# A change to a kernel

A Trainium2 kernel in raw Bass. Each change is traced through the code before it is run; then its result is given, and at the end why.

## The inputs

From the reference program:

~~~python
kernel_name = 'mk_metaformer_d2_conv_nhwc128_r4_4540d4'
~~~

The reference program's inputs, by name, type and shape:

~~~text
x: float32 [16, 24, 24, 32]
L0_conv_Wf: float32 [32, 68]
L0_conv_bf: float32 [68]
L0_conv_k0: float32 [3, 3, 1, 32]
L0_conv_k1: float32 [5, 5, 1, 32]
L0_conv_k2: float32 [7, 7, 1, 32]
L0_conv_Wh: float32 [32, 32]
L0_conv_bh: float32 [32]
L0_conv_gamma: float32 [32]
L0_conv_beta: float32 [32]
L0_conv_Wp: float32 [32, 32]
L0_conv_bp: float32 [32]
L0_ffn_W: float32 [32, 32]
L0_ffn_V: float32 [32, 32]
L0_ffn_gamma: float32 [32]
L0_ffn_beta: float32 [32]
L1_conv_in_w: float32 [128, 32]
L1_conv_conv_w: float32 [64, 4]
L1_conv_conv_b: float32 [64]
L1_conv_x_w: float32 [34, 64]
L1_conv_dt_w: float32 [64, 2]
L1_conv_dt_b: float32 [64]
L1_conv_A_log: float32 [64, 16]
L1_conv_D: float32 [64]
L1_conv_out_w: float32 [32, 64]
L1_ffn_router_w: float32 [32, 8]
L1_ffn_router_b: float32 [8]
L1_ffn_expert_w: float32 [8, 32, 32]
L1_ffn_expert_b: float32 [8, 32]
~~~

## The kernel

This version passes the check below. Parts that the changes do not touch are left out, as marked.

~~~python
import numpy as np
import concourse.bass as bass
from concourse import mybir
from contextlib import ExitStack
B, H, W, C = 16, 24, 24, 32
L = H * W
HALF = L // 2
BLOCK = 144
BLOCKS = L // BLOCK
GROUPS = 4
J = B // GROUPS
N = J * L
LEVELS = 3
KS = [3, 5, 7]
KB = C // GROUPS
CP = C // 2
ROWS = GROUPS * H
# ... lines 18 to 24 stand in the diff
WARM = 40
SETS = 2
JS = J // SETS
GROUP = 4
DI, DS, DC = 64, 16, 4
# ... lines 30 to 33 left out
EX = 8
# ... lines 35 to 37 left out
RUN = HALF // 32
NT = L // 32 * J
MAIN = [("ident", 128), ("cent", 128), ("msel", 44), ("gavg", 128), ("fw", 128), ("vt", 128),
        ("xwd", 128), ("dtw", 128), ("bcw", 128), ("bsel", 2 * DS), ("inwx", DI), ("inwz", DI),
        ("convw", DC * DI), ("outw", 32), ("rw", GROUPS * EX), ("rb", EX),
# ... lines 43 to 49 stand in the diff
    for name, width in fields:
        out[name] = slice(at, at + width)
        at += width
    return out, at
MAIN_AT, MAIN_W = places(MAIN)
FRONT_AT, FRONT_W = places(FRONT)
MOE_AT, MOE_W = places(MOE)
def build_program(nc, x_in, main_in, front_in, rows_in, experts_in, toeplitz_in, out):
    f32, bf16, i32 = mybir.dt.float32, mybir.dt.bfloat16, mybir.dt.int32
    ALU, ACT, AX = mybir.AluOpType, mybir.ActivationFunctionType, mybir.AxisListType
    ctx = ExitStack()
    with ctx:
        def sb(name, shape, dt=f32):
            return ctx.enter_context(nc.sbuf_tensor(name, shape, dt))[:, :]
        def sem(name):
            return ctx.enter_context(nc.semaphore(name))
        PM = sb("main_params", [128, MAIN_W])
        EWB = sb("experts", [128, MOE_W])
        RSEL = sb("row_selectors", [128, BLOCKS * 128])
        IDLE = sb("idle", [128, BANK], bf16)
# ... lines 70 to 77 stand in the diff
        WDT = sb("w_dt", [128, 128])
        FLAG = sb("flag", [1, 1], i32)
        SEL = sb("selectors", [BR, DS * 128], bf16)
        NEGI = sb("neg_ident", [BR, BR], bf16)
        BCD = nc.dram_tensor("bc_rows", (B, 2, 2, DS, L), f32, kind="Internal").ap()
        BIG = sb("big", [128, 4 * T2])
        PS = ctx.enter_context(nc.psum_tensor("banks", [128, 8, BANK], f32))
        pos = [0]
        def big(cols):
            v = BIG[:, pos[0]:pos[0] + cols]
            pos[0] += cols
            assert pos[0] <= 4 * T2
            return v
        PF = big(FRONT_W)
        TW = big(TW_W)
# ... lines 93 to 105 stand in the diff
        STARTS = big(J * (CHUNKS - 1)).rearrange("p (j c) -> p j c", j=J)
        DIFF = big(J * (CHUNKS - 1)).rearrange("p (j c) -> p j c", j=J)
        SDIAG = big(128)
        pos[0] = 0
        XC = big(T2)
        GZ = big(T2)
        DT = [big(L) for _ in range(3)]
        DDIAG = big(128)
        CT = [big(2 * L) for _ in range(5)]
        BT = [big(L) for _ in range(3)]
        DECAY = [big(L) for _ in range(3)]
        DTX = [big(L) for _ in range(2)]
        SPLIT = [big(L // 2).bitcast(bf16)[0:BR, :] for _ in range(4)]
        STAGE = [big(L)[64:128, :] for _ in range(3)]
# ... lines 120 to 128 left out
        YC, YT = ([big(J * HALF) for _ in range(2)] for _ in range(2))
        assert pos[0] <= 2 * T2
        SQ = RING[:, 0:N]
        GLOBAL = RING[:, N:2 * N]
# ... lines 133 to 149 left out
        def fpar(name):
            return PF[:, FRONT_AT[name]]
        def epar(name):
            return EWB[:, MOE_AT[name]]
        def pair(p, rows=slice(0, 128)):
# ... lines 155 to 157 left out
        def img(t, j, rows=slice(0, 128)):
            return t[rows, j * L:(j + 1) * L].rearrange("p (a c) -> p a c", a=2)
        def pair_matmul(p, lhsT, rhs, at, rows=slice(0, 128), start=True, stop=True, again=False):
            for a in range(2):
                last = nc.tensor.matmul(PS[rows, 2 * p + a, 0:HALF], lhsT,
                                        rhs[:, bass.ds(at + a * HALF, HALF)], start=start, stop=stop,
                                        skip_group_check=again)
            return last
        x_loaded = [sem(f"x_loaded{a}") for a in range(2)]
        first_loaded = sem("first_loaded")
        main_loaded, front_loaded = sem("main_loaded"), sem("front_loaded")
        rows_loaded, experts_loaded = sem("rows_loaded"), sem("experts_loaded")
        consts_set = sem("consts_set")
# ... lines 171 to 178 stand in the diff
        glob_mask, gadd_mm, gadd_set, glob_added = sem("glob_mask"), sem("gadd_mm"), sem("gadd_set"), sem("glob_added")
        mod_mm, xo_set = sem("mod_mm"), sem("xo_set")
        wpg_set, bp_mm, bp_set = sem("wpg_set"), sem("bp_mm"), sem("bp_set")
        proj_mm, x1_set = sem("proj_mm"), sem("x1_set")
        wx_mm, wx_set, stats_set, stats_mm = sem("wx_mm"), sem("wx_set"), sem("stats_set"), sem("stats_mm")
# ... lines 184 to 201 left out
        weighted, y_added, gated_y = sem("weighted"), sem("y_added"), sem("gated_y")
        out_mm, x3_part, x3_set = sem("out_mm"), sem("x3_part"), sem("x3_set")
        lg_mm, lg_step, lg_sub, lg_exp, lg_second = (sem("lg_mm"), sem("lg_step"), sem("lg_sub"), sem("lg_exp"),
                                                     sem("lg_second"))
# ... lines 206 to 215 stand in the diff
            return t.rearrange("p (g y i) -> p g y i", g=GROUPS, y=H)[:, :, a * H // 2:(a + 1) * H // 2, :]
        def half_banks(kh, r):
            return PS[:, 4 * kh + 2 * r:4 * kh + 2 * r + 2, 0:2 * COLS].rearrange("p b (k c) -> p b k c", k=2)
        def half_cols(t, kh, r):
            return t.rearrange("p (h b k r c) -> p h r b k c", h=2, b=2, k=2, r=2)[:, kh, r]
        def offsets(l):
            r = KS[l] // 2
# ... lines 223 to 259 left out
        QUAD_OF = {user: k % 2 for k, user in enumerate(QUADS)}
        def first_chunk(k):
            return max(0, -(k // CHUNK))
        def at_step(t, k, shift=0, images=slice(0, J)):
            c0 = first_chunk(k)
# ... lines 265 to 275 left out
        def quad(q):
            return PS[:, 4 * q:4 * q + 4, 0:HALF]
        def halves(t, a):
            return t.rearrange("p (y c) -> p y c", y=J)[:, :, a * HALF:(a + 1) * HALF]
        def quad_bank(q):
            return lambda r: 4 * q + r
        def own(w):
            return lambda r: w[:, C * r:C * (r + 1)]
        def plain(t, a):
            return lambda rows, c: t[rows, c * L + a * HALF:c * L + (a + 1) * HALF]
        def strips(bank, weights, src, start, stop):
            for r in range(GROUPS):
                rows = slice(C * r, C * (r + 1))
                for c in range(GROUPS):
                    last = nc.tensor.matmul(PS[C * c:C * (c + 1), bank(r), 0:HALF], weights(r)[rows, :], src(rows, c),
                                            start=start, stop=stop)
            return last
        def keep_warm(times, cols=BANK, bank=2):
            for _ in range(times):
                nc.tensor.matmul(PS[:, bank, 0:cols], IDLE[:, 0:128], IDLE[:, 0:cols], start=True, stop=True)
        def ln_pe(pe, n, src, ready, turn=False, aside=None):
            for a in range(2):
                ready(a)
                if turn:
                    last = strips(quad_bank(a), own(par("cent")), plain(src, a), True, True)
                else:
                    for y in range(J):
                        last = nc.tensor.matmul(PS[:, 4 * a + y, 0:HALF], par("cent"),
                                                src[:, y * L + a * HALF:y * L + (a + 1) * HALF], start=True, stop=True)
                last.then_inc(ln_cent, 1)
            pe.wait_ge(ln_sq, 2 * n + 2)
            pe.wait_ge(ln_copy, 2 * n + 1)
            for q in range(BLOCKS):
                for y in range(J):
                    last = nc.tensor.matmul(PS[C * y:C * (y + 1), 0, 0:BLOCK], par("msel")[:, 12 - 4 * q:44 - 4 * q],
                                            SQ[:, y * L + q * BLOCK:y * L + (q + 1) * BLOCK],
                                            start=q == 0, stop=q == BLOCKS - 1)
            last.then_inc(ln_var, 1)
            if aside is not None:
                aside()
            keep_warm(6)
            if n == 0:
                pe.wait_ge(rows_loaded, 16)
            pe.wait_ge(ln_rstd, n + 1)
            pe.wait_ge(ln_copy, 2 * n + 2)
            for q in range(BLOCKS):
                for y in range(J):
                    rows = slice(C * y, C * (y + 1))
                    last = nc.tensor.matmul(PS[:, 4 * (q // 2) + y, q % 2 * BLOCK:(q % 2 + 1) * BLOCK],
                                            RSEL[rows, q * 128:(q + 1) * 128], STD[rows, :], start=True, stop=True)
                if q % 2 == 1:
                    last.then_inc(ln_back, 1)
        def bring_table(function, i):
            nc.scalar.activation(SPARE[:, i:i + 1], EPS[:, 0:1], function)
        def ln_act(act, n, eps):
            bring_table(ACT.Sqrt, n)
            for a in range(2):
                act.wait_ge(ln_cent, 2 * n + a + 1)
# ... lines 334 to 340 stand in the diff
            if aside is not None:
                aside()
            dve.wait_ge(ln_std, n + 1)
            nc.vector.reciprocal(STD, STD).then_inc(ln_rstd, 1)
# ... lines 345 to 350 stand in the diff
        @block.sync
        def _(sp):
            sp.dma_start(halves(X, 0), halves(x_in, 0)).then_inc(x_loaded[0], 16)
            first = MAIN_AT["msel"].stop
            sp.dma_start(PM[:, 0:first], main_in[:, 0:first]).then_inc(first_loaded, 16)
            sp.dma_start(halves(X, 1), halves(x_in, 1)).then_inc(x_loaded[1], 16)
            for l in range(LEVELS):
                part = slice(TW_AT[l], (TW_AT + [TW_W])[l + 1])
                sp.dma_start(TW[:, part], toeplitz_in[:, part]).then_inc(toeplitz_loaded[l], 16)
# ... lines 360 to 364 left out
            def spread_rows(dst, b, w, s, count, loaded):
                for d in range(2):
                    rows = BCD[b, w, d, s:s + count].rearrange("s t -> (s t)")
                    sp.dma_start(dst[d * DI:(d + 1) * DI, :], rows.unsqueeze(0).to_broadcast([DI, count * L])).then_inc(loaded, 16)
# ... lines 369 to 390 left out
            for a in range(2):
                for v in range(2):
                    js = slice(2 * v, 2 * v + 2)
                    sp.wait_ge(turned_y, 2 * a + v + 1)
                    for g in range(GROUPS):
                        rows = YT[a][C * g:C * (g + 1), :].rearrange("p (j x) -> p j x", j=J)
                        sp.dma_start(out_v[a, g, :, js, :], rows[:, js, :]).then_inc(stored, 16)
            sp.wait_ge(stored, 16 * 4 * GROUPS)
        @block.gpsimd
# ... lines 400 to 406 stand in the diff
                    there = XNR[:, j * L + (1 - a) * HALF:j * L + (2 - a) * HALF]
                    nc.gpsimd.tensor_copy(there, XN[:, j * L + a * HALF:j * L + (a + 1) * HALF][:, ::-1]).then_inc(turned, 1)
            def step_sizes(b):
                pool.wait_ge(sp_set, b + 1)
                nc.gpsimd.tensor_tensor(DT[b % 3], DT[b % 3], TMP[b % 2], ALU.add).then_inc(dt_set, 1)
# ... lines 412 to 416 left out
                nc.gpsimd.tensor_tensor(DTX[b % 2], DT[b % 3], image(XC, b), ALU.mult).then_inc(dtx_set, 1)
            def inputs_on_pool(n):
# ... lines 419 to 422 left out
                nc.gpsimd.tensor_tensor(SLOT[n % SLOTS], BT[m % 3], DTX[n // DS % 2], ALU.mult).then_inc(u_pool, 1)
            def weigh(k):
# ... lines 425 to 427 left out
                nc.gpsimd.tensor_tensor(slots, slots, CT[k % 5], ALU.mult).then_inc(weighted, 1)
# ... lines 429 to 434 left out
                if n >= 0 and n % DS == 9 and n // DS + 1 < B:
                    step_sizes(n // DS + 1)
        @block.scalar
        def _(act):
# ... lines 439 to 447 stand in the diff
                dst, bias = {"q": (QS, fpar("bq")), "global": (GLOBAL, fpar("bg3"))}[kind]
                nc.scalar.activation(halves(dst, a), quad(q), ACT.Identity, bias=bias).then_inc(lin_act, 1)
            for l in range(LEVELS):
                for kh in range(2):
                    if (l, kh) in LINEAR:
                        linear_out(LINEAR[l, kh], 1 - kh)
# ... lines 454 to 464 stand in the diff
                act.wait_ge(stats_set, J * (a + 1))
                nc.scalar.activation(halves(WX, a), quad(a), ACT.Copy).then_inc(wx_set, 1)
            act.wait_ge(var_set, 1)
            nc.scalar.activation(SDEV, NVAR, ACT.Sqrt, bias=EPS[:, 2:3], scale=-1.0).then_inc(sdev_set, 1)
# ... lines 469 to 496 left out
            def stage_rows(b, p):
# ... lines 498 to 500 left out
                nc.scalar.activation(img(STAGE[b % 3], 0, slice(0, 64)), pair(p, slice(64, 128)), ACT.Copy).then_inc(staged, 1)
                if b >= 4:
                    act.wait_ge(u_dve, (b - 3) * (DS - len(POOL_U)))
                nc.scalar.activation(img(SPLIT[b % 4], 0, slice(0, 96)), pair(p, slice(0, 96)), ACT.Copy).then_inc(high_set, 1)
            def middle(b, p):
                act.wait_ge(rest_mm, b + 1)
                nc.scalar.activation(img(SPLIT[b % 4], 0, slice(0, 64)), pair(p, slice(0, 64)), ACT.Copy).then_inc(middle_set, 1)
            def low(b, p):
                act.wait_ge(last_mm, b + 1)
                nc.scalar.activation(img(SPLIT[b % 4], 0, slice(0, 32)), pair(p, slice(0, 32)), ACT.Copy).then_inc(low_set, 1)
            def conv_out(u):
                act.wait_ge(conv_mm, u + 1)
                nc.scalar.activation(four(XC, u // 2, u % 2), quad(QUAD_OF[("conv", u)]), ACT.Silu, bias=par("convb")).then_inc(xc_set, 1)
            def z_out(u):
                act.wait_ge(z_mm, u + 1)
                nc.scalar.activation(four(GZ, u // 2, u % 2), quad(QUAD_OF[("z", u)]), ACT.Silu).then_inc(z_set, 1)
# ... lines 517 to 522 left out
            def softplus(b, step):
# ... lines 524 to 529 left out
                elif step == 1:
                    act.wait_ge(sp_step, 3 * b + 1)
                    nc.scalar.activation(TMP[b % 2], TMP[b % 2], ACT.Exp, scale=-1.0).then_inc(sp_step, 1)
# ... lines 533 to 540 left out
            def decay(n):
# ... lines 542 to 552 left out
                nc.scalar.activation(out, DT[b % 3], ACT.Exp, scale=ANEG[:, s:s + 1]).then_inc(decay_set, 1)
# ... lines 554 to 570 left out
            for a in range(2):
                act.wait_ge(ln_cent, 2 * 4 + a + 1)
                nc.scalar.activation(halves(SQ, a), quad(a), ACT.Square).then_inc(ln_sq, 1)
# ... lines 574 to 578 left out
            act.wait_ge(lg_second, 1)
            nc.scalar.activation(DROW[:, 0:NT], MROW[:, NT:2 * NT], ACT.Exp).then_inc(lg_exp, 1)
        @block.vector
        def _(dve):
# ... lines 583 to 589 stand in the diff
                width = n.stop - n.start
                dst = CT0.rearrange("p (n b y) -> p n b y", n=CG * 2 * GROUPS, y=3)[:, n, 4 * a:4 * a + 4]
                here = PS[:, 4 * a:4 * a + 4, 0:3 * CG * 2 * GROUPS].rearrange("p b (y n) -> p n b y", y=3)[:, n]
                bias = fpar("bcg")[:, n].unsqueeze(2).unsqueeze(3).to_broadcast([128, width, 4, 3])
                nc.vector.tensor_tensor(dst, here, bias, ALU.add).then_inc(ctx_dve, 1)
            dve.wait_ge(ctx_mm, 1)
            bring_ctx(0, slice(0, CG))
            dve.wait_ge(ctx_mm, 2)
            bring_ctx(1, slice(0, CP // 2))
            bring_ctx(1, slice(CP // 2, CG))
            nc.vector.tensor_scalar(WPG, fpar("wp"), fpar("gamma"), None, ALU.mult).then_inc(wpg_set, 1)
# ... lines 601 to 643 stand in the diff
                dve.wait_ge(bp_mm, 1)
                nc.vector.tensor_tensor(BPG, PS[:, 1, 0:1], fpar("bp"), ALU.add).then_inc(bp_set, 1)
            ln_dve(dve, 1, XN, proj_bias)
            dve.wait_ge(bp_set, 1)
            for a in range(2):
                dve.wait_ge(proj_mm, a + 1)
                nc.vector.scalar_tensor_tensor(out=halves(X, a), in0=quad(a), scalar=BPG, in1=halves(X, a),
                                               op0=ALU.add, op1=ALU.add).then_inc(x1_set, 1)
            ln_dve(dve, 2, XN)
            nc.vector.memset(YP[:, :, 0:1], 0.0).then_inc(y_zero, 1)
            nc.vector.memset(at_step(YP, -WARM), 0.0).then_inc(y_zero, 1)
            for i in range(2 * J):
                dve.wait_ge(wx_mm, i // J + 1)
                nc.vector.bn_stats(STATS[:, 6 * i:6 * i + 6], PS[:, i, 0:HALF]).then_inc(stats_set, 1)
# ... lines 658 to 670 left out
            nc.vector.scalar_tensor_tensor(out=NVAR, in0=mean, scalar=mean, in1=MEXT[:, 1:2],
                                           op0=ALU.mult, op1=ALU.subtract).then_inc(var_set, 1)
# ... lines 673 to 677 left out
            def drive_group(g):
                q, r = -((GROUP * g - WARM) // CHUNK), (GROUP * g - WARM) % CHUNK
                c0 = max(0, q)
                for h in range(SETS):
# ... lines 682 to 685 left out
                    nc.vector.tensor_scalar(group_bank(g, h)[:, :, :, c0:].rearrange("p k j c -> p j c k"), wx, BSCALE, BSHIFT,
                                            ALU.mult, ALU.subtract).then_inc(driven[h], 1)
# ... lines 688 to 690 left out
            nc.vector.tensor_scalar(SDIAG, par("ident"), BSCALE, None, ALU.mult).then_inc(sdiag_set, 1)
            nc.vector.tensor_scalar(BBIAS, BSHIFT, -1.0, None, ALU.mult).then_inc(sdiag_set, 1)
            drive_group(2)
            dve.wait_ge(main_loaded, 16)
            nc.vector.tensor_tensor(XCW.rearrange("p (k d) -> p k d", k=DC), par("convw").rearrange("p (k d) -> p k d", k=DC),
                                    par("inwx").unsqueeze(1).to_broadcast([128, DC, DI]), ALU.mult).then_inc(xcw_set, 1)
            nc.vector.tensor_copy(SEL.rearrange("p (k c) -> p k c", c=DI),
                                  par("bsel")[0:BR, :].unsqueeze(2).to_broadcast([BR, 2 * DS, DI])).then_inc(sel_set, 1)
            drive_group(3)
            nc.vector.tensor_scalar(NEGI[:, :], par("ident")[0:BR, 0:BR], -1.0, None, ALU.mult).then_inc(sel_set, 1)
            nc.vector.tensor_scalar(DDIAG, par("ident"), par("dvec"), None, ALU.mult).then_inc(sel_set, 1)
# ... lines 702 to 714 left out
            nc.vector.tensor_reduce(NDIFF, DIFF, AX.XY, ALU.max).then_inc(ndiff_set, 1)
# ... lines 716 to 718 left out
            for a in range(2):
                nc.vector.tensor_tensor(halves(X, a), halves(X, a), YP[:, :, 1 + a * HALF:1 + (a + 1) * HALF],
                                        ALU.add).then_inc(x2_set, 1)
            ln_dve(dve, 3, XN)
            for b in range(PREPARED):
                p = 2 * QUAD_OF[("rows", b)]
                dve.wait_ge(v_mm, b + 1)
                nc.vector.tensor_scalar(img(DT[b], 0), pair(p), par("dtb"), None, ALU.add).then_inc(v_set, 1)
                dve.wait_ge(bc_mm, b + 1)
                nc.vector.tensor_copy(img(SPLIT[b], 0, slice(0, 96)), pair(p + 1, slice(0, 96))).then_inc(high_set, 1)
                nc.vector.tensor_copy(img(STAGE[b], 0, slice(0, 64)), pair(p + 1, slice(64, 128))).then_inc(staged, 1)
                dve.wait_ge(rest_mm, b + 1)
                nc.vector.tensor_copy(img(SPLIT[b], 0, slice(0, 64)), pair(p + 1, slice(0, 64))).then_inc(middle_set, 1)
                dve.wait_ge(last_mm, b + 1)
                nc.vector.tensor_copy(img(SPLIT[b], 0, slice(0, 32)), pair(p + 1, slice(0, 32))).then_inc(low_set, 1)
            dve.wait_ge(aexp_set, 1)
            nc.vector.tensor_scalar(ANEG, AEXP, -1.0, None, ALU.mult).then_inc(a_set, 1)
            def inputs_on_dve(n):
# ... lines 737 to 740 left out
                nc.vector.tensor_tensor(u, u, DTX[n // DS % 2], ALU.mult).then_inc(u_dve, 1)
            def scan(n):
                dve.wait_ge(decay_set, n + 1)
                slot, place = SLOT[n % SLOTS], row(place_of(("tile", n)))
                if n in POOL_TILES:
                    dve.wait_ge(u_pool, POOL_TILES.index(n) + 1)
                    nc.vector.tensor_tensor_scan(slot, place, slot, 0.0, ALU.mult, ALU.add).then_inc(scanned, 1)
                else:
# ... lines 749 to 751 left out
                    nc.vector.tensor_tensor_scan(slot, DECAY[m % 3], place, 0.0, ALU.mult, ALU.add).then_inc(scanned, 1)
            def gate_image(b):
                dve.wait_ge(y_added, DS * (b + 1))
                dve.wait_ge(z_set, 2 * (b // GROUPS + 1))
                nc.vector.tensor_tensor(img(GZ, b), img(GZ, b), pair(Y_PAIR), ALU.mult).then_inc(gated_y, 1)
# ... lines 757 to 767 left out
            for j in range(J):
                for d in range(2):
# ... lines 770 to 773 left out
                    nc.vector.tensor_tensor(img(X, j), pair(p), img(X, j), ALU.add).then_inc(x3_set if d else x3_part, 1)
            for a in range(2):
                dve.wait_ge(ln_sq, 2 * 4 + a + 1)
                nc.vector.tensor_copy(halves(XN, a), quad(a)).then_inc(ln_copy, 1)
# ... lines 778 to 811 left out
            nc.vector.tensor_reduce(m2, t3(LG), AX.X, ALU.max).then_inc(lg_second, 1)
# ... lines 813 to 823 left out
            def weigh_x(k, u):
# ... lines 825 to 829 left out
                nc.vector.tensor_tensor(XW[k % 3].rearrange("p (g t) -> p g t", g=GROUPS)[:, gs, :], PS[:, gs, 0:HALF],
                                        halves(XN, a)[:, gs, :], ALU.mult).then_inc(weighed_x, 1)
            def sum_y(a, v):
                js = slice(2 * v, 2 * v + 2)
                dve.wait_ge(ex_mm, EX * (a + 1))
                nc.vector.tensor_tensor(YC[a].rearrange("p (j t) -> p j t", j=J)[:, js, :],
                                        PS[:, 4 + 2 * v:6 + 2 * v, 0:HALF], halves(X, a)[:, js, :],
                                        ALU.add).then_inc(summed_y, 1)
            def turn_y(a, v):
                js = slice(2 * v, 2 * v + 2)
                dve.wait_ge(summed_y, 2 * a + v + 1)
                runs = YC[a].rearrange("p (j r i) -> p j i r", j=J, i=RUN)
                nc.vector.transpose(YT[a].rearrange("p (j i c) -> p j i c", j=J, i=RUN)[:, js], runs[:, js]).then_inc(turned_y, 1)
            for k in range(len(UNITS)):
                for u in range(2):
                    weigh_x(k, u)
                if k == 2:
                    nc.vector.tensor_tensor(t3(S2), t3(PR), over(share), ALU.mult).then_inc(weights_set, 1)
# ... lines 848 to 857 left out
        @block.tensor
        def _(pe):
            pe.wait_ge(consts_set, 1)
            keep_warm(12)
# ... lines 862 to 896 stand in the diff
                for i, dy in enumerate(offsets(l)):
                    ys = slice(max(0, -dy), H - max(0, dy))
                    there = slice(ys.start + dy, ys.stop + dy)
# ... lines 900 to 907 stand in the diff
                return last
            for l in range(LEVELS):
                pe.wait_ge(toeplitz_loaded[l], 16)
                for kh in range(2):
                    if l == 0:
# ... lines 913 to 964 stand in the diff
                strips(quad_bank(a), own(WPG), plain(XN, a), True, True).then_inc(proj_mm, 1)
            ln_pe(pe, 2, X, lambda a: pe.wait_ge(x1_set, a + 1), turn=True)
            for a in range(2):
                pe.wait_ge(ln_out, 2 * 2 + a + 1)
                strips(quad_bank(a), own(par("fw")), plain(XN, a), True, True).then_inc(wx_mm, 1)
# ... lines 970 to 980 left out
            for q, k in enumerate(REC_STEPS):
                for h in range(SETS):
# ... lines 983 to 986 left out
                    nc.tensor.matmul(step_place(k, h), par("vt"), at_step(YP, k, 0, images_of(h)), start=False, stop=True,
                                     skip_group_check=True).then_inc(rec_mm[h], 1)
# ... lines 989 to 1001 left out
            ln_pe(pe, 3, X, lambda a: pe.wait_ge(x2_set, a + 1), turn=True)
            pe.wait_ge(ln_out, 2 * 3 + 2)
# ... lines 1004 to 1017 left out
            def z_unit(u):
                q, at = QUAD_OF[("z", u)], u * HALF
# ... lines 1020 to 1029 left out
            def take_high(b, p):
                pe.wait_ge(high_set, b + 1)
                pair_matmul(p, NEGI[:, 0:64], SPLIT[b % 4], 0, slice(0, 64), start=False, again=True).then_inc(rest_mm, 1)
            def take_middle(b, p):
                pe.wait_ge(middle_set, b + 1)
                pair_matmul(p, NEGI[:, 0:32], SPLIT[b % 4], 0, slice(0, 32), start=False, again=True).then_inc(last_mm, 1)
            pe.wait_ge(wdt_set, 1)
            pe.wait_ge(sel_set, 3)
            for k, user in enumerate(QUADS):
                if k >= 2:
                    kind, i = QUADS[k - 2]
                    pe.wait_ge({"conv": xc_set, "z": z_set, "rows": low_set}[kind], i + 1)
# ... lines 1042 to 1109 left out
            for a in range(2):
                strips(quad_bank(a), own(par("cent")), plain(X, a), True, True).then_inc(ln_cent, 1)
# ... lines 1112 to 1132 left out
            def spread_w(k, u):
# ... lines 1134 to 1136 left out
                for g in (2 * u, 2 * u + 1):
                    rows = slice(C * g, C * (g + 1))
# ... lines 1139 to 1166 left out
def lay_out(inputs):
# ... lines 1168 to 1176 left out
    def down(w, times=GROUPS):
        return np.tile(w.reshape(w.shape[0], -1), (times, 1))
    main, front = np.zeros((128, MAIN_W), f), np.zeros((128, FRONT_W), f)
    def put(name, w):
        where = MAIN_AT if name in MAIN_AT else FRONT_AT
        (main if name in MAIN_AT else front)[0:w.shape[0], where[name]] = w
    eye, one = np.eye(128, dtype=f), blocks(np.full((C, C), 1.0 / C, f))
# ... lines 1184 to 1188 left out
    put("msel", msel.reshape(128, 44))
    rows = np.zeros((J, 2 * BLOCKS, GROUPS, BLOCKS, GROUPS, C), f)
    for q in range(BLOCKS):
        for g in range(GROUPS):
            rows[:, q, g, q, g, :] = 1.0
    rows = rows.reshape(128, BLOCKS * 128)
    put("gavg", np.tile(np.eye(C, dtype=f) / GROUPS, (GROUPS, GROUPS)))
    put("ones", np.ones((128, 1), f))
    wf, bf = a["L0_conv_Wf"], a["L0_conv_bf"]
    put("wq", blocks(wf[:, 0:C]))
    wcg, bcg = np.zeros((GROUPS, C, 2, CG, GROUPS), f), np.zeros((2, 2, C, CG, 2, GROUPS), f)
    for c0 in range(2):
# ... lines 1201 to 1224 stand in the diff
    for l in range(LEVELS):
        taps = a[f"L0_conv_k{l}"].reshape(KS[l], KS[l], C)
        t = np.zeros((32, KS[l], C, 32), f)
        for xi in range(W):
# ... lines 1229 to 1240 stand in the diff
        put(name, down(a["L0_conv_" + key]))
    put("fw", blocks(a["L0_ffn_W"].T))
    put("vt", blocks(a["L0_ffn_V"].T))
    put("fgam", down(a["L0_ffn_gamma"]))
    put("fbet", down(a["L0_ffn_beta"]))
    iw, xw = a["L1_conv_in_w"], a["L1_conv_x_w"]
    put("inwx", np.tile(iw[0:DI].T, (GROUPS, 1)))
    put("inwz", np.tile(iw[DI:].T, (GROUPS, 1)))
    put("convw", np.tile(a["L1_conv_conv_w"].T.reshape(1, DC * DI), (128, 1)))
    put("xwd", blocks(xw[0:DR], 2))
    put("dtw", blocks(a["L1_conv_dt_w"].T, 2))
    bcw = np.zeros((2, DI, 4, 2, DS), f)
# ... lines 1253 to 1268 left out
    put("rb", np.tile(a["L1_ffn_router_b"].reshape(1, EX), (128, 1)))
# ... lines 1270 to 1292 left out
~~~

## The check

Each version is built for the chip and then run in the instruction-level simulator with its race detector on. The run must end, and the outputs must be finite and agree with the reference within bounds. A version can fail by a data race, a semaphore race, a deadlock, NaN or inf, wrong values, a read of memory that it has not written, or a refusal by the build. The simulator fills memory that was never written with NaN and refuses most reads of bytes that still belong to an earlier tile.

## Change 1, to the kernel above

~~~diff
--- before.py
+++ after.py
@@ -18,7 +18,7 @@
 COLS = 2 * ROWS
 TB = CP * COLS
 CG = CP + LEVELS
-TW_AT = [0, KS[0] * CP * 64, KS[0] * CP * 64 + KS[1] * KB * 64]
+TW_AT = [0, KS[0] * CP * 64, (KS[0] + KS[1]) * CP * 64]
 TW_W = TW_AT[2] + KS[2] * CP * 64
 CHUNK = 12
 CHUNKS = L // CHUNK
@@ -43,7 +43,7 @@
         ("convb", 1), ("dvec", 1), ("dtb", 1), ("alog", DS), ("fgam", 1), ("fbet", 1), ("ones", 1)]
 MOE = [("ew", EX * C), ("bj", J * 128), ("esel", EX * 128)]
 FRONT = [("wcg", 2 * CG * GROUPS), ("wq", 128), ("wg3", 128), ("wha", 128), ("whb", 128), ("whu", C), ("wp", 128),
-         ("rep", 128), ("sumx", 128), ("bcg", CG * 2 * GROUPS), ("jmask", J), ("bq", 1), ("bg3", 1), ("bh", 1),
+         ("sumx", 128), ("bcg", CG * 2 * GROUPS), ("jmask", J), ("bq", 1), ("bg3", 1), ("bh", 1),
          ("gamma", 1), ("beta", 1), ("bp", 1)]
 def places(fields):
     at, out = 0, {}
@@ -70,8 +70,7 @@
         STD = sb("std", [128, BLOCK])
         XCW = sb("conv_weights", [128, DC * DI])
         X = sb("residual", [128, N])
-        XNW = sb("normed", [128, N + 8])
-        XN = XNW[:, 0:N]
+        XN = sb("normed", [128, N])
         RING = sb("ring", [128, 8 * L])
         EPS = sb("eps", [128, 3])
         SM = sb("small", [128, 128])
@@ -93,13 +92,13 @@
         CT0 = big(CG * COLS)
         A1, B2, C3 = big(TB), big(TB), big(TB)
         P0, P1, P2 = CT0[:, 0:TB], A1, B2
-        P0T, P1T = big(TB), big(TB)
+        P0T, P1T = TW[:, 0:TB], big(TB)
+        PADDED = C3
         P2T = P0
         QS = big(N)
         XO = QS
         WPG = big(128)
-        GA = big(2 * 2 * COLS)
-        GG, GGT, GMASK, GADD = big(128), big(128), big(GROUPS * J), big(J)
+        YS, GG, GGT, GMASK, GADD = big(128), big(128), big(128), big(GROUPS * J), big(J)
         pos[0] = 0
         WX = big(N)
         YP = big(J * (L + 1)).rearrange("p (j t) -> p j t", j=J)
@@ -171,8 +170,8 @@
         ln_cent, ln_copy, ln_sq, ln_var = sem("ln_cent"), sem("ln_copy"), sem("ln_sq"), sem("ln_var")
         ln_std, ln_rstd, ln_back, ln_out = sem("ln_std"), sem("ln_rstd"), sem("ln_back"), sem("ln_out")
         toeplitz_loaded = [sem(f"toeplitz_loaded{l}") for l in range(LEVELS)]
-        tail_zero = sem("tail_zero")
-        ctx_mm, ctx_dve, rep_mm, ga_set = sem("ctx_mm"), sem("ctx_dve"), sem("rep_mm"), sem("ga_set")
+        pads_zero = sem("pads_zero")
+        ctx_mm, ctx_dve, summed_c = sem("ctx_mm"), sem("ctx_dve"), sem("summed_c")
         tap_mm, gelu_set, lin_mm, lin_act, gated = (sem("tap_mm"), sem("gelu_set"), sem("lin_mm"), sem("lin_act"),
                                                     sem("gated"))
         turned_p, sum_mm, glob_set, glob_turned = sem("turned_p"), sem("sum_mm"), sem("glob_set"), sem("glob_turned")
@@ -206,10 +205,12 @@
         weights_set, turned_w, turned_b = sem("weights_set"), sem("turned_w"), sem("turned_b")
         w_spread, weighed_x, ex_mm = sem("w_spread"), sem("weighed_x"), sem("ex_mm")
         summed_y, turned_y, stored = sem("summed_y"), sem("turned_y"), sem("stored")
-        LINEAR = {(1, 0): ("q", 0), (1, 1): ("global", 0), (2, 0): ("q", 1), (2, 1): ("global", 1)}
+        LINEAR = {(0, 1): ("q", 0), (1, 0): ("q", 1), (1, 1): ("global", 0), (2, 0): ("global", 1)}
         LINEARS = list(LINEAR.values())
         def by_pair(t):
             return t.rearrange("p (n m y) -> p n m y", n=CP, y=H)
+        def padded(rows, j, a):
+            return PADDED.rearrange("p (b y j x) -> p b j y x", b=2, y=H, j=2)[rows, j // 2, j % 2, a * H // 2:(a + 1) * H // 2, 0:W]
         def by_row(t, a):
             return t.rearrange("p (i g y) -> p g y i", i=C, g=GROUPS)[:, :, a * H // 2:(a + 1) * H // 2, :]
         def turned_row(t, a):
@@ -334,7 +335,7 @@
                 nc.scalar.activation(halves(SQ, a), quad(a), ACT.Square).then_inc(ln_sq, 1)
             act.wait_ge(ln_var, n + 1)
             nc.scalar.activation(STD, PS[:, 0, 0:BLOCK], ACT.Sqrt, bias=EPS[:, eps:eps + 1]).then_inc(ln_std, 1)
-        def ln_dve(dve, n, dst, aside=None):
+        def ln_dve(dve, n, dst, aside=None, to_padded=False):
             for a in range(2):
                 dve.wait_ge(ln_sq, 2 * n + a + 1)
                 nc.vector.tensor_copy(halves(dst, a), quad(a)).then_inc(ln_copy, 1)
@@ -345,6 +346,14 @@
             dve.wait_ge(ln_copy, 2 * n + 2)
             for a in range(2):
                 dve.wait_ge(ln_back, 2 * n + a + 1)
+                if to_padded:
+                    for b in range(2):
+                        js = slice(2 * b, 2 * b + 2)
+                        here = PADDED.rearrange("p (b y j x) -> p b j y x", b=2, y=H, j=2)[:, b, :, a * H // 2:(a + 1) * H // 2, 0:W]
+                        last = nc.vector.tensor_tensor(here, halves(dst, a)[:, js].rearrange("p j (y x) -> p j y x", x=W),
+                                                       quad(a)[:, js].rearrange("p j (y x) -> p j y x", x=W), ALU.mult)
+                    last.then_inc(ln_out, 1)
+                    continue
                 nc.vector.tensor_tensor(halves(dst, a), halves(dst, a), quad(a), ALU.mult).then_inc(ln_out, 1)
         UNITS = [(a, e) for a in range(2) for e in range(EX)]
         block = ctx.enter_context(nc.Block())
@@ -400,7 +409,7 @@
         def _(pool):
             pool.dma_start(PF, front_in).then_inc(front_loaded, 16)
             pool.dma_start(RSEL, rows_in).then_inc(rows_loaded, 16)
-            nc.gpsimd.memset(XNW[:, N:N + 8], 0.0).then_inc(tail_zero, 1)
+            nc.gpsimd.memset(PADDED, 0.0).then_inc(pads_zero, 1)
             for a in range(2):
                 pool.wait_ge(ln_out, 2 * 3 + a + 1)
                 for j in range(J):
@@ -439,9 +448,6 @@
             act.wait_ge(consts_set, 4)
             ln_act(act, 0, 0)
             bring_table(ACT.Gelu, 8)
-            act.wait_ge(rep_mm, 1)
-            nc.scalar.activation(GA.rearrange("p (l j c) -> p j l c", l=2, j=2),
-                                 PS[:, 4:6, 0:2 * COLS].rearrange("p j (l c) -> p j l c", l=2), ACT.Copy).then_inc(ga_set, 1)
             def linear_out(u, q):
                 kind, a = u
                 act.wait_ge(lin_mm, LINEARS.index(u) + 1)
@@ -454,11 +460,10 @@
                     act.wait_ge(tap_mm, 2 * l + kh + 1)
                     for r in range(2):
                         nc.scalar.activation(half_cols((A1, B2, C3)[l], kh, r), half_banks(kh, r), ACT.Gelu).then_inc(gelu_set, 1)
-            for kh in range(2):
-                act.wait_ge(sum_mm, kh + 1)
-                nc.scalar.activation(GG[:, 64 * kh:64 * (kh + 1)], PS[:, 4 * kh, 0:64], ACT.Gelu, scale=1.0 / L).then_inc(glob_set, 1)
+            act.wait_ge(sum_mm, 1)
+            nc.scalar.activation(GG, PS[:, 7, 320:448], ACT.Gelu, scale=1.0 / L).then_inc(glob_set, 1)
             act.wait_ge(gadd_mm, 1)
-            nc.scalar.activation(GADD, PS[:, 5, 0:J], ACT.Copy).then_inc(gadd_set, 1)
+            nc.scalar.activation(GADD, PS[:, 7, 320:320 + GROUPS], ACT.Copy).then_inc(gadd_set, 1)
             ln_act(act, 1, 1)
             ln_act(act, 2, 2)
             for a in range(2):
@@ -583,7 +588,8 @@
             nc.vector.memset(IDLE, 0.0).then_inc(consts_set, 1)
             for i, eps in enumerate((1e-6, 1e-3, 1e-5)):
                 nc.vector.memset(EPS[:, i:i + 1], eps).then_inc(consts_set, 1)
-            ln_dve(dve, 0, XN)
+            dve.wait_ge(pads_zero, 1)
+            ln_dve(dve, 0, XN, to_padded=True)
             dve.wait_ge(front_loaded, 16)
             def bring_ctx(a, chans):
                 n = slice(chans.start * 2 * GROUPS, chans.stop * 2 * GROUPS)
@@ -601,43 +607,47 @@
             def gate(l, kh):
                 src, dst = (A1, B2, C3)[l], (P0, P1, P2)[l]
                 half = slice(kh * TB // 2, (kh + 1) * TB // 2)
-                cols = COLS if l == 1 else 2 * COLS
-                g = CT0[:, (CP + 1) * COLS:(CP + 2) * COLS] if l == 1 else GA[:, l // 2 * cols:(l // 2 + 1) * cols]
+                g = CT0[:, (CP + l) * COLS:(CP + l + 1) * COLS]
+                dve.wait_ge(ctx_dve, 3)
                 dve.wait_ge(gelu_set, 2 * (2 * l + kh + 1))
-                if l != 1:
-                    dve.wait_ge(ga_set, 1)
-                n = TB // 2 // cols
-                nc.vector.tensor_tensor(dst[:, half].rearrange("p (n c) -> p n c", c=cols),
-                                        src[:, half].rearrange("p (n c) -> p n c", c=cols),
-                                        g.unsqueeze(1).to_broadcast([128, n, cols]), ALU.mult).then_inc(gated, 1)
+                nc.vector.tensor_tensor(dst[:, half].rearrange("p (n c) -> p n c", c=COLS),
+                                        src[:, half].rearrange("p (n c) -> p n c", c=COLS),
+                                        g.unsqueeze(1).to_broadcast([128, CP // 2, COLS]), ALU.mult).then_inc(gated, 1)
             def turn(l, a):
                 dve.wait_ge(gated, 2 * l + 2)
                 if l == 2:
                     dve.wait_ge(turned_p, 2)
                 nc.vector.transpose(turned_row((P0T, P1T, P2T)[l], a), by_row((P0, P1, P2)[l], a)).then_inc(turned_p, 1)
+            def sum_rows(kh):
+                dve.wait_ge(gelu_set, 2 * (2 * 2 + kh + 1))
+                nc.vector.tensor_reduce(YS[:, 64 * kh:64 * (kh + 1)],
+                                        C3[:, kh * TB // 2:(kh + 1) * TB // 2].rearrange("p (i y) -> p i y", y=H),
+                                        AX.X, ALU.add).then_inc(summed_c, 1)
             for l in range(LEVELS):
                 for kh in range(2):
+                    if l == 2:
+                        sum_rows(kh)
                     gate(l, kh)
                 turn(l, 0)
                 if l == 2:
-                    dve.wait_ge(glob_set, 2)
+                    dve.wait_ge(glob_set, 1)
                     nc.vector.transpose(GGT.rearrange("p (g x) -> p g x", g=GROUPS),
                                         GG.rearrange("p (i g) -> p g i", g=GROUPS)).then_inc(glob_turned, 1)
                     dve.wait_ge(glob_turned, 1)
-                    per_group = GGT.rearrange("p (g x) -> p g x", g=GROUPS)[:, :, 0:1]
-                    nc.vector.tensor_tensor(GMASK.rearrange("p (g j) -> p g j", g=GROUPS),
-                                            per_group.to_broadcast([128, GROUPS, J]),
-                                            fpar("jmask").unsqueeze(1).to_broadcast([128, GROUPS, J]), ALU.mult).then_inc(glob_mask, 1)
+                    per_group = GGT.rearrange("p (g x) -> p x g", g=GROUPS)[:, 0:1, :]
+                    nc.vector.tensor_tensor(GMASK.rearrange("p (j g) -> p j g", j=J),
+                                            per_group.to_broadcast([128, J, GROUPS]),
+                                            fpar("jmask").unsqueeze(2).to_broadcast([128, J, GROUPS]), ALU.mult).then_inc(glob_mask, 1)
                 turn(l, 1)
             dve.wait_ge(gadd_set, 1)
             dve.wait_ge(lin_act, len(LINEARS))
             for a in range(2):
                 dve.wait_ge(mod_mm, a + 1)
-                for j in range(J):
-                    here = slice(j * L + a * HALF, j * L + (a + 1) * HALF)
-                    nc.vector.scalar_tensor_tensor(out=GLOBAL[:, here], in0=GLOBAL[:, here], scalar=GADD[:, j:j + 1],
-                                                   in1=PS[:, 4 * a + j, 0:HALF], op0=ALU.mult, op1=ALU.add).then_inc(glob_added, 1)
-                dve.wait_ge(glob_added, J * (a + 1))
+                for g in range(GROUPS):
+                    here = slice(g * L + a * HALF, g * L + (a + 1) * HALF)
+                    nc.vector.scalar_tensor_tensor(out=GLOBAL[:, here], in0=GLOBAL[:, here], scalar=GADD[:, g:g + 1],
+                                                   in1=PS[:, 4 * a + g, 0:HALF], op0=ALU.mult, op1=ALU.add).then_inc(glob_added, 1)
+                dve.wait_ge(glob_added, GROUPS * (a + 1))
                 nc.vector.scalar_tensor_tensor(out=halves(XO, a), in0=halves(GLOBAL, a), scalar=fpar("bh"), in1=halves(QS, a),
                                                op0=ALU.add, op1=ALU.mult).then_inc(xo_set, 1)
             def proj_bias():
@@ -862,35 +872,23 @@
             pe.wait_ge(first_loaded, 16)
             ln_pe(pe, 0, X, lambda a: pe.wait_ge(x_loaded[a], 16))
             pe.wait_ge(front_loaded, 16)
-            pe.wait_ge(tail_zero, 1)
-            def ctx_rows(ys):
-                for y in ys:
-                    for j in range(J):
+            def ctx_rows(a):
+                for y in range(a * H // 2, (a + 1) * H // 2):
+                    for j1 in range(2):
                         for c0 in range(2):
-                            strip = 2 * (j // 2) + c0
-                            here = PS[C * strip:C * (strip + 1), y // 3, 0:3 * CG * 2 * GROUPS]
-                            here = here.rearrange("p (y c q) -> p y c q", y=3, c=CG)[:, y % 3, :, GROUPS * (j % 2):GROUPS * (j % 2 + 1)]
-                            last = nc.tensor.matmul(here, XNW[:, j * L + y * W:j * L + y * W + 32],
-                                                    fpar("wcg")[:, c0 * CG * GROUPS:(c0 + 1) * CG * GROUPS], start=True, stop=True)
+                            w = fpar("wcg")[:, c0 * CG * GROUPS:(c0 + 1) * CG * GROUPS]
+                            here = PS[64 * c0:64 * (c0 + 1), y // 3, 0:3 * CG * 2 * GROUPS]
+                            here = here.rearrange("p (y c q) -> p y c q", y=3, c=CG)[:, y % 3, :, GROUPS * j1:GROUPS * (j1 + 1)]
+                            at = 64 * (j1 * H + y)
+                            last = nc.tensor.matmul(here, PADDED[:, at:at + 64], w, start=True, stop=True)
                 return last
-            pe.wait_ge(ln_out, 1)
-            ctx_rows(range(H // 2 - 1))
-            pe.wait_ge(ln_out, 2)
-            ctx_rows([H // 2 - 1]).then_inc(ctx_mm, 1)
-            ctx_rows(range(H // 2, H)).then_inc(ctx_mm, 1)
-            def spread_gates():
-                gates = CT0[:, TB:TB + LEVELS * COLS].rearrange("p (l c) -> p l c", l=LEVELS)[:, 0:LEVELS:2, :]
-                pe.wait_ge(ctx_dve, 3)
-                for r in range(2):
-                    rows = slice(64 * r, 64 * r + 32)
-                    last = nc.tensor.matmul(PS[:, 4 + r, 0:2 * COLS], fpar("rep")[rows, :], gates[rows], start=True, stop=True)
-                last.then_inc(rep_mm, 1)
+            for a in range(2):
+                pe.wait_ge(ln_out, a + 1)
+                ctx_rows(a).then_inc(ctx_mm, 1)
             def linear(u, q):
                 kind, a = u
                 w = {"q": fpar("wq"), "global": fpar("wg3")}[kind]
-                for j in range(J):
-                    last = nc.tensor.matmul(PS[:, 4 * q + j, 0:HALF], w, XN[:, j * L + a * HALF:j * L + (a + 1) * HALF],
-                                            start=True, stop=True)
+                last = strips(quad_bank(q), own(w), lambda rows, j: padded(rows, j, a), True, True)
                 last.then_inc(lin_mm, 1)
             def conv_block(l, kh, k):
                 src = by_pair((CT0[:, 0:TB], A1, B2)[l])
@@ -900,8 +898,7 @@
                     for r in range(2):
                         rows = slice(64 * r, 64 * (r + 1))
                         for q in range(2):
-                            n = (dy + KS[l] // 2) * KB + k if l == 1 else (dy + KS[l] // 2) * CP + 2 * k + q
-                            at = TW_AT[l] + 64 * n
+                            at = TW_AT[l] + 64 * ((dy + KS[l] // 2) * CP + 2 * k + q)
                             dst = PS[64 * q:64 * (q + 1), 4 * kh + 2 * r + k % 4 // 2, k % 2 * COLS:(k % 2 + 1) * COLS]
                             last = nc.tensor.matmul(dst.rearrange("p (m y) -> p m y", y=H)[:, :, ys], TW[rows, at:at + 64],
                                                     src[rows, 2 * k + q, :, there], start=i == 0, stop=i == KS[l] - 1)
@@ -913,52 +910,50 @@
                         pe.wait_ge(ctx_dve, 2 + kh)
                     else:
                         pe.wait_ge(gelu_set, 2 * (2 * (l - 1) + kh + 1))
-                    if (l, kh) == (0, 1):
-                        pe.wait_ge(ga_set, 1)
-                    if l >= 1 and (l, kh) != (1, 0):
-                        pe.wait_ge(lin_act, 2 * l + kh - 2)
+                    if l >= 1:
+                        pe.wait_ge(lin_act, 2 * (l - 1) + kh + 1)
                     for k in range(4 * kh, 4 * kh + 4):
                         last = conv_block(l, kh, k)
-                        if (l, kh, k) == (0, 0, 0):
-                            spread_gates()
                         if (l, kh) in LINEAR and k % 4 == 2:
                             pe.wait_ge(gelu_set, 2 * (2 * l + kh))
                             linear(LINEAR[l, kh], 1 - kh)
                     last.then_inc(tap_mm, 1)
+            def by_j(a, g, src, w, start, stop):
+                for j in range(J):
+                    last = nc.tensor.matmul(PS[C * j:C * (j + 1), 4 * a + g, 0:HALF], fpar(w)[:, C * j:C * (j + 1)],
+                                            turned_row(src, a)[:, g, :, 0:W], start=start, stop=stop, skip_group_check=True)
+                return last
+            def modulate(a, g):
+                by_j(a, g, P0T, "wha", True, False)
+                by_j(a, g, P1T, "whb", False, False)
+            def finish(a):
+                pe.wait_ge(turned_p, 2 * 2 + a + 1)
+                for g in range(GROUPS):
+                    last = by_j(a, g, P2T, "wha", False, True)
+                last.then_inc(mod_mm, 1)
             pe.wait_ge(lin_act, len(LINEARS))
-            for kh in range(2):
-                pe.wait_ge(gelu_set, 2 * (2 * 2 + kh + 1))
-                per_row = C3[:, kh * TB // 2:(kh + 1) * TB // 2].rearrange("p (i y) -> p i y", y=H)
-                for y in range(H):
-                    last = nc.tensor.matmul(PS[:, 4 * kh, 0:64], fpar("sumx"), per_row[:, :, y], start=y == 0, stop=y == H - 1)
-                last.then_inc(sum_mm, 1)
-            def by_j(a, src, w, start, stop):
-                for j in range(J):
-                    for g in range(GROUPS):
-                        last = nc.tensor.matmul(PS[C * g:C * (g + 1), 4 * a + j, 0:HALF], fpar(w)[:, C * j:C * (j + 1)],
-                                                turned_row(src, a)[:, g, :, 0:W], start=start, stop=stop)
-                return last
-            def modulate(a):
-                pe.wait_ge(turned_p, 2 * 1 + a + 1)
-                by_j(a, P0T, "wha", True, False)
-                by_j(a, P1T, "whb", False, False)
-            pe.wait_ge(glob_set, 1)
-            modulate(0)
-            pe.wait_ge(turned_p, 2 * 2 + 1)
-            by_j(0, P2T, "wha", False, True).then_inc(mod_mm, 1)
+            pe.wait_ge(gelu_set, 2 * (2 * 2 + 1))
+            pe.wait_ge(turned_p, 2 * 2)
+            for g in range(GROUPS):
+                modulate(0, g)
+            pe.wait_ge(summed_c, 2)
+            nc.tensor.matmul(PS[:, 7, 320:448], fpar("sumx"), YS, start=True, stop=True).then_inc(sum_mm, 1)
+            for g in range(GROUPS):
+                if g == GROUPS - 1:
+                    pe.wait_ge(glob_set, 1)
+                modulate(1, g)
+            finish(0)
             pe.wait_ge(glob_mask, 1)
-            for g in range(GROUPS):
-                last = nc.tensor.matmul(PS[C * g:C * (g + 1), 5, 0:J], fpar("whu"), GMASK[:, g * J:(g + 1) * J],
-                                        start=True, stop=True)
+            for j in range(J):
+                last = nc.tensor.matmul(PS[C * j:C * (j + 1), 7, 320:320 + GROUPS], fpar("whu"),
+                                        GMASK[:, j * GROUPS:(j + 1) * GROUPS], start=True, stop=True, skip_group_check=True)
             last.then_inc(gadd_mm, 1)
             pe.wait_ge(gadd_set, 1)
-            modulate(1)
-            pe.wait_ge(turned_p, 2 * 2 + 2)
-            by_j(1, P2T, "wha", False, True).then_inc(mod_mm, 1)
+            finish(1)
             def proj_bias():
                 nc.tensor.matmul(PS[:, 1, 0:1], fpar("wp"), fpar("beta"), start=True, stop=True).then_inc(bp_mm, 1)
             pe.wait_ge(main_loaded, 16)
-            ln_pe(pe, 1, XO, lambda a: pe.wait_ge(xo_set, a + 1), turn=True, aside=proj_bias)
+            ln_pe(pe, 1, XO, lambda a: pe.wait_ge(xo_set, a + 1), aside=proj_bias)
             pe.wait_ge(wpg_set, 1)
             for a in range(2):
                 pe.wait_ge(ln_out, 2 * 1 + a + 1)
@@ -1201,24 +1196,25 @@
         chans = list(range(C + c0, 2 * C, 2)) + list(range(2 * C, 2 * C + LEVELS))
         for g in range(GROUPS):
             wcg[g, :, c0, :, g] = wf[:, chans]
-        bcg[:, c0] = bf[chans].reshape(CG, 1, 1)
+        bcg[c0] = bf[chans].reshape(CG, 1, 1)
     put("wcg", wcg.reshape(128, -1))
     put("bcg", bcg.reshape(128, -1))
     put("wg3", blocks(np.tile(wf[:, 2 * C + 3:], (1, C))))
     put("bq", down(bf[0:C]))
     put("bg3", np.tile(bf[2 * C + 3:].reshape(1, -1), (128, 1)))
     wh = a["L0_conv_Wh"]
-    whb = np.zeros((2, 2, CP, 2, J, C), f)
+    by_bits = wh.reshape(KB, 2, 2, C)
+    wha, whb, whu = (np.zeros((2, 2, KB, 2, 2, J, C), f) for _ in range(3))
+    jmask = np.zeros((2, 2, KB, 2, 2, J), f)
     for j in range(J):
-        whb[j // 2, :, :, j % 2, j, :] = wh.reshape(CP, 2, C).transpose(1, 0, 2)
+        j1, j0 = j // 2, j % 2
+        wha[:, j0, :, :, j1, j, :] = by_bits.transpose(1, 0, 2, 3)
+        whb[:, j0, :, :, j1, j, :] = by_bits.transpose(2, 0, 1, 3)
+        jmask[:, j0, :, :, j1, j] = 1.0
+    put("wha", wha.reshape(128, 128))
     put("whb", whb.reshape(128, 128))
-    wha = np.zeros((GROUPS, KB, J, J, C), f)
-    for j in range(J):
-        wha[:, :, j, j, :] = wh.reshape(KB, GROUPS, C).transpose(1, 0, 2)
-    put("wha", wha.reshape(128, 128))
-    put("whu", wha.sum(3).reshape(128, C))
-    put("jmask", np.tile(np.eye(J, dtype=f), (32, 1)))
-    put("rep", np.tile(np.eye(C, dtype=f), (GROUPS, GROUPS)))
+    put("whu", wha.sum(5).reshape(128, C))
+    put("jmask", jmask.reshape(128, J))
     put("sumx", blocks(np.ones((C, C), f)))
     put("wp", blocks(a["L0_conv_Wp"]))
     toeplitz = []
@@ -1229,12 +1225,12 @@
             for xo in range(W):
                 if abs(xi - xo) <= KS[l] // 2:
                     t[xi, :, :, xo] = taps[:, xi - xo + KS[l] // 2, :]
-        pairs = np.zeros((2, 32, KS[l], CP, 2, 32), f)
+        bits = t.reshape(32, KS[l], KB, 2, 2, 32)
+        bits = bits.transpose(3, 0, 1, 2, 4, 5) if l == 1 else bits.transpose(4, 0, 1, 2, 3, 5)
+        pairs = np.zeros((2, 2, 32, KS[l], CP, 2, 32), f)
         for r in range(2):
-            pairs[r, :, :, :, r, :] = t[:, :, r::2, :]
-        pairs = pairs.reshape(64, KS[l], CP, 64)
-        by_half = (pairs[:, :, 0::2], pairs[:, :, 1::2]) if l == 1 else (pairs, pairs)
-        t = np.concatenate([h.reshape(64, -1) for h in by_half], 0)
+            pairs[:, r, :, :, :, r, :] = bits.reshape(2, 32, KS[l], CP, 32)
+        t = pairs.reshape(128, -1)
         toeplitz.append(t)
     toeplitz = np.ascontiguousarray(np.concatenate(toeplitz, 1))
     for name, key in (("bh", "bh"), ("gamma", "gamma"), ("beta", "beta"), ("bp", "bp")):
~~~

### Trace

1. Hunks in order.
- `TW_AT`/`TW_W`: level 1 weights widen from `KB` to `CP` blocks.
- `FRONT`: `rep` goes.
- `XNW` becomes plain `XN`.
- `P0T` moves into `TW[:, 0:TB]`, `PADDED = C3`, `YS` replaces `GA`.
- Semaphores: `pads_zero`, `summed_c` in; `tail_zero`, `rep_mm`, `ga_set` out.
- `LINEAR` is rekeyed; `padded` is added.
- `ln_dve` gains `to_padded`.
- Pool memsets `PADDED`.
- ACT: `GG` read once from bank 7 cols 320:448, `GADD` from bank 7 cols 320:324.
- DVE: `gate`, `sum_rows`, `GMASK` order, loop over `g`.
- PE: 64-column `ctx_rows`, `linear` by `strips`, `by_j` per `g`, sum and gadd matmuls in bank 7, LN 1 without `turn`.
- Host layout: `bcg`, `wha`, `whb`, `whu`, `jmask`, Toeplitz pairs.

2. Sizes. TB = 16·192 = 3072, CG·COLS = 3648, N = 2304. `TW_AT` = [0, 3072, 8192], `TW_W` = 15360 = 15·16·64, the Toeplitz width that the host builds. `FRONT_W` = 1114. The first layout ends at 1114 + 15360 + 3648 + 3·3072 + 3072 + 2304 + 128 + 384 + 16 + 4 = 35246 columns. `T2` is on an omitted line; if it is 16·576 = 9216, the cap is 36864.

3. Does anything touch `C3` while it serves as `PADDED`? Pool memsets it, DVE holds `dve.wait_ge(pads_zero, 1)`, PE holds `ln_out`. View (b, y, j, x) is 2·24·2·32 = 3072. The last reader is the linear of (2,0), issued before `last.then_inc(tap_mm, 1)` for that block; Gelu of level 2 waits `tap_mm` 5. The Trainium skill's TensorE page says matmuls start and complete in program order, so that closes.

4. Does `ln_out` cover both b halves? Only b = 1 increments, on VectorE's FIFO after b = 0. The shapes are [128, 2, 12, 24] on both sides, three free dims. `ctx_rows(0)` reads y 0..11 for both j1, all written at a = 0, and writes banks 0..3, which `quad(0)` has released by `ln_out` 1. `ctx_rows(1)` uses banks 4..7 after `ln_out` 2. No row overruns now, since each read is exactly 64 columns inside `PADDED`.

5. Is `P0T` over live weights? `TW[:, 0:3072]` is level 0 only. `turn(0, a)` waits `gated` 2, and `gate(0, 1)` waits `gelu_set` 4, thus `tap_mm` 2: level 0 convolutions have finished. Level 1 starts at 3072.

6. Linear schedule. The order is q0 at (0,1) on banks 0..3, q1 at (1,0) on 4..7, global0 at (1,1) on 0..3, global1 at (2,0) on 4..7. Before each, `gelu_set` must reach 2, 4, 6, 8: the Gelu reads of those banks are done. Convolutions (1,0), (1,1), (2,0), (2,1) wait `lin_act` 1, 2, 3, 4, each matching the linear that last used their banks. ACT runs `linear_out` before that block's Gelu, and PE issues the linear at k%4 = 2 before `tap_mm`. No cycle appears.

7. Channel bits. CT0 has partition (c0, j0, x), column (n, j1, g, y), c = 2n + c0. `conv_block` puts r (old partition bit) into n = 2k + r and q into the partition. After level 0: partition bit1, n = 2k + bit0; after level 1 they swap; after level 2 as after level 0. Toeplitz `transpose(4,0,1,2,3,5)` for levels 0, 2 and `(3,0,1,2,4,5)` for level 1 give exactly the input orders. `wha` uses (bit1, k, bit0), `whb` (bit0, k, bit1), which fit P0/P2 and P1. The DVE transpose yields partition (bit, j0, n, j1), as `wha` reshapes. `bcg[c0]` agrees too.

8. Global branch. `sum_rows` gives 128 columns (n, j1, g), `sumx` sums x inside 32-blocks, columns x ≥ 24 hold Gelu(0) = 0. `GMASK` is (j, g), `jmask` picks j; gadd output partition (j, c), column g. `YS` is complete at `summed_c` 2 before PE reads it. Values would be right. XO is now (j, c) by g, so LN 1 without `turn` and the `strips` projection return to (g, c).

9. Bank 7 accesses. `sum_mm` writes 320:448 after `summed_c` 2, which follows Gelu (2,1) reading banks 4..7. ACT reads it; PE holds `pe.wait_ge(glob_set, 1)` before `modulate(1, 3)`. ACT reads bank 7 into `GADD` and PE holds `pe.wait_ge(gadd_set, 1)` before `finish(1)`. No unordered access to the bank: no collision.

10. What do the written bits in bank 7 hold? Trace a = 1, g = 3 on PE.
- `modulate(1, 3)`: `by_j(a, g, P0T, "wha", True, False)` starts columns 0:288 of bank 7 in all four quadrants, and P1T with `start=False` adds.
- `finish(0)`: banks 0..3 only.
- The gadd loop writes `PS[C * j:C * (j + 1), 7, 320:320 + GROUPS]` with `start=True, stop=True, skip_group_check=True`, for j = 0..3, one per quadrant.
- `finish(1)`: g = 3 issues `by_j(a, g, P2T, "wha", False, True)` on bank 7, columns 0:288.

11. Could disjoint columns protect the open group? The Trainium skill's PSUM page says no: a start clears the bits of the entire 2 KiB bank on each written quadrant, and a group still open there then overwrites at its next non-start matmul, with no error. Gadd covers quadrants 0..3 between `modulate(1, 3)` and `finish(1)`, so all bits of columns 0:288 are clear. The P2T matmul replaces the P0T + P1T sum. `skip_group_check` only mutes a test. Earlier code ran gadd in bank 5 before `modulate(1)` opened its groups; that order is gone.

12. Does the first bank 7 start matter as well? The `sum_mm` matmul starts before `modulate(1, 3)` opens, and its result is consumed by then. Banks 4..6 of a = 1 see no foreign start, nor do banks 0..3. Damage is confined to group g = 3, second half: `GLOBAL*GADD + PS` takes level 2's modulation alone, for four images.

13. Does that reach the output? `XO` feeds LN 1, the projection and the residual X, hence every later stage of these images. Values stay finite.

14. Weighing. Ordering, bits, layout and (subject to the omitted `T2`) space hold. The cleared bank 7 accumulation is certain on every schedule, since it is PE program order, and nothing raises an error. The forecast is finite but wrong results; the remaining doubt is whether the loss stays under the check's bound.

Verdict before the run: it gives wrong values (chance of passing: 10 in 100).

### Result

The version passed the check.

## Why change 1 passed

A near version failed with a data race:

~~~text
PsumBankConflict: PSUM bank conflict (core 0): PE WRITE(banks) and the earlier Activation READ(banks) both use PSUM bank 0, partitions 0-31, and nothing orders them: the earlier instruction is Activation instruction #18 and engine PE is only synchronized with Activation instructions through #17.
Prior Instruction I-1489 : ACT Activation wait:S[tap_mm]>=5 out=[dt.float32@big_set+26266:[[36864, 128], [384, 4], [1, 192]]] in=[dt.float32@banks_set:[[4096, 128], [512, 2], [1, 384]], 0, 1, 0] func=ActivationFunctionType.Gelu  update:S[gelu_set]++1
[cut]
~~~

From that version to this one:

~~~diff
--- before.py
+++ after.py
@@ -933,4 +933,5 @@
                 last.then_inc(mod_mm, 1)
             pe.wait_ge(lin_act, len(LINEARS))
+            pe.wait_ge(gelu_set, 2 * (2 * 2 + 1))
             pe.wait_ge(turned_p, 2 * 2)
             for g in range(GROUPS):
~~~

The easiest place to break is PE's first `modulate(0, g)`. It starts groups in banks 0 to 3, where level 2's Gelu for kh = 0 reads through `half_banks(kh, r)`. The removed sum loop held `pe.wait_ge(gelu_set, 2 * (2 * 2 + kh + 1))`; the new code needs its own copy, `pe.wait_ge(gelu_set, 2 * (2 * 2 + 1))`, which is 10. Increments 9 and 10 are exactly the r = 0 and r = 1 Gelus of that half.

The near version differs by this line alone. Its remaining waits stop short: `lin_act` 4 comes from `linear_out` for (2, 0), which ACT issues just before that Gelu, and `turned_p` 4 needs only level 1. The message agrees: ACT #18, waiting `tap_mm` at 5 and updating `gelu_set`, conflicts with a PE write in bank 0, and PE is ordered only through #17. The PE writer is not named; it is likely the g = 0 start.

Banks 4 to 7 are closed by `pe.wait_ge(summed_c, 2)`: `sum_rows(1)` waits `gelu_set` 12. In bank 7, `glob_set` and `gadd_set` order ACT's reads.

The rule, one bank and quadrant not shared by two unordered engines, comes from the message and the PSUM page.

The trace in hindsight. Step 14 went wrong as a forecast of the check; step 10 only lists the program order, which is as printed. The gadd `start=True` does fall in bank 7 between `modulate(1, 3)` and `finish(1)`, and by the PSUM page it clears the whole bank's bits in all four quadrants. The trace assumed that the simulator clears that much and judged it likely that the loss would exceed the bounds, a doubt that step 14 kept open; neither was shown. The pass does not show the page's consequence. Either the simulator clears less, or the error stayed small; the run does not say which. On a chip the page still predicts overwritten sums for g = 3, second half (not run).

No step visited the wait before `modulate(0, g)`. Step 9 checked bank 7 only, and "no collision" left banks 0 to 3 unproved; `half_banks` against `by_j`, with the `lin_act` order, shows the need.

Step 8 calls x ≥ 24 columns; x lies on partitions in `C3`. Step 2's open cap is settled by the message's row stride of 36864, above 35246.

To carry over. When a matmul loop that carried an engine wait is removed, check that the next writer of the same PSUM banks is still ordered after the last reader, by a wait of its own or through another engine's. A start in the bank and quadrant of a group still open is a chip hazard by the PSUM page even where the simulator's check passes.
